# Two-batch decoder layer with cross-attention and a routed gated feed-forward

A Trainium2 kernel in raw Bass, and a series of changes to it. Each change is traced through the code, then its result is given.

The kernel is written per engine with explicit semaphores: the tensor engine projects, scores and multiplies, the vector engine reduces and normalizes, the scalar engine does exponentials and PSUM copies, the Pool engine does small elementwise work, and the sync and scalar queues load data. After a prelude, the tensor, scalar and vector engines walk the same `STEPS` loop, in which score n runs at step n, and unit u's exponentials and value products at steps u + `E_LAG` and u + `PV_LAG`. `bank_orders` numbers the uses of the two `ring` pairs by the scores and `num_den`, and the side uses of `y_bank` and `ring[0]`. `ring_full`, `ring_free`, `side_full` and `side_free` count those uses, so count k + 1 stands for place k as long as the signals come in the numbered order. Queries and keys are split into three bf16 parts, and the row maximum is subtracted through extra packed rows before the exponential.

## The inputs

The reference program's inputs, by name, type and shape:

~~~text
x: float32 [2, 256, 128]
ctx_1024: float32 [2, 512, 128]
L0_attn_router_w: float32 [1, 128]
L0_attn_router_b: float32 [1]
L0_attn_wq: float32 [256, 128]
L0_attn_wk: float32 [256, 128]
L0_attn_wv: float32 [256, 128]
L0_xattn_Wq: float32 [16, 128, 8]
L0_xattn_bq: float32 [16, 8]
L0_xattn_Wk: float32 [16, 128, 8]
L0_xattn_bk: float32 [16, 8]
L0_xattn_Wv: float32 [16, 128, 8]
L0_xattn_bv: float32 [16, 8]
L0_xattn_Wo: float32 [128, 128]
L0_xattn_bo: float32 [128]
L0_ffn_Wg_s: float32 [256, 128]
L0_ffn_Wu_s: float32 [256, 128]
L0_ffn_Wd_s: float32 [128, 256]
L0_ffn_Wg: float32 [8, 256, 128]
L0_ffn_Wu: float32 [8, 256, 128]
L0_ffn_Wd: float32 [8, 128, 256]
L0_ffn_Wr: float32 [8, 128]
L0_ffn_rb: float32 [8]
~~~

## The kernel

This version passes the check below.

~~~python
import numpy as np
import concourse.bass as bass
from concourse import mybir
from contextlib import ExitStack
F32 = mybir.dt.float32
BF16 = mybir.dt.bfloat16
F32R = mybir.dt.float32r
ALU = mybir.AluOpType
ACT = mybir.ActivationFunctionType
AX = mybir.AxisListType
P = 128
B, T, S, D = 2, 256, 512, 128
H, DH = 16, 8
INNER, EXPERTS = 256, 8
FFNS = EXPERTS + 1
TT, SC, IC = T // P, S // P, INNER // P
KEEP = T // 2
EPS = 1e-5
SCALE = 1.0 / float(np.sqrt(DH))
BF16_ONES = float(np.array([0x3F803F80], np.uint32).view(np.float32)[0])
Q_PART = [0, 0, 0, 1, 1, 2]
K_PART = [0, 1, 2, 0, 1, 0]
SLOTS, MAX_ROW, PACK = len(Q_PART), 64, 96
GROUPS = 4
UNITS = B * GROUPS * SC
E_LAG, PV_LAG = 8, 9
MAX_LAG = 1
LATE = ((31, 33, 35, 36), (UNITS + PV_LAG, UNITS + PV_LAG + 2, UNITS + PV_LAG + 4, UNITS + PV_LAG + 5))
ROUTE_AT = (39, UNITS + PV_LAG + 8)
def plan():
    extras, experts = {6: [("x1T", 1)], 8: [("q", 1)], 11: [("v", 1)]}, {}
    for g in range(B * GROUPS):
        extras.setdefault(GROUPS * (g + 1) + MAX_LAG, []).append(("max_rows", g))
    for b in range(B):
        for n, kind in zip(LATE[b], ("num_den", "attn_out", "x2T", "logits")):
            extras.setdefault(n, []).append((kind, b))
    first = UNITS + PV_LAG
    for f in range(B * FFNS):
        experts[first + f] = f
    return extras, experts, first + B * FFNS
EXTRAS, EXPERT_AT, STEPS = plan()
def bank_orders():
    ring, side = [], [("x1T", 0), ("q", 0)]
    for n in range(STEPS):
        ring += [("score", n)] if n < B * H else []
        for item in EXTRAS.get(n, []):
            (ring if item[0] == "num_den" else side).append(item)
    places, user = {}, [0, 0]
    for k, item in enumerate(ring):
        pair = k % 2 if item != ("num_den", 1) else 0
        places[item] = (k, pair, user[pair])
        user[pair] = k + 1
    return places, {item: k for k, item in enumerate(side)}
def decoder_layer(nc, x_rows, x_flip, row_router, ctx_t, wq_bq, wk_bk, wv, wo_wr, bv_bo_br, w_gate, w_up, w_down, out):
    ctx = ExitStack()
    with ctx:
        def sb(name, shape, dt=F32):
            return ctx.enter_context(nc.sbuf_tensor(name, shape, dt))
        def sem(name):
            return ctx.enter_context(nc.semaphore(name))
        x_sb = sb("x_sb", [P, B * TT, D])
        flip_sb = sb("flip_sb", [P, B * TT, D])
        row_sb = sb("row_sb", [P, D + 1])
        rw_w, rw_b = row_sb[:, 0:D], row_sb[:, D:D + 1]
        ctx_sb = sb("ctx_sb", [P, B * S])
        wqb_sb, wkb_sb = sb("wqb_sb", [P, P + 1]), sb("wkb_sb", [P, P + 1])
        wq_sb, bq_sb, wk_sb, bk_sb = wqb_sb[:, 0:P], wqb_sb[:, P:P + 1], wkb_sb[:, 0:P], wkb_sb[:, P:P + 1]
        wv_sb = sb("wv_sb", [P, H * DH])
        wor_sb = sb("wor_sb", [P, D + EXPERTS])
        wo_sb, wr_sb = wor_sb[:, 0:D], wor_sb[:, D:D + EXPERTS]
        bias_sb = sb("bias_sb", [P, 2 * D + EXPERTS])
        bv_sb, bo_sb, br_sb = bias_sb[:, 0:D], bias_sb[:, D:2 * D], bias_sb[:, 2 * D:2 * D + EXPERTS]
        wg_sb = sb("wg_sb", [P, FFNS, INNER])
        wu_sb = sb("wu_sb", [P, FFNS, INNER])
        wd_sb = sb("wd_sb", [P, FFNS, IC, D])
        wg_hi, wg_lo, wu_hi, wu_lo = (sb(n, [P, FFNS, INNER], F32R) for n in ("wg_hi", "wg_lo", "wu_hi", "wu_lo"))
        ident = sb("ident", [P, P])
        ident_b = sb("ident_b", [P, P], BF16)
        earlier = sb("earlier", [P, TT, T])
        earlier8 = sb("earlier8", [P, TT, EXPERTS, EXPERTS])
        all_one = sb("all_one", [P, T])
        pick = sb("pick", [P, 2, 2, P])
        neg_half = sb("neg_half", [P, TT])
        inv_e = sb("inv_e", [P, TT, EXPERTS])
        warm = sb("warm", [P, 1])
        rw = sb("rw", [P, B * TT])
        rw_wide = sb("rw_wide", [P, B * TT, P])
        rw_dot, above, ties, rank, kept = (sb(n, [P, B * TT]) for n in ("rw_dot", "above", "ties", "rank", "kept"))
        stats = sb("stats", [P, B * TT, 6])
        moments = sb("moments", [P, B * TT, 2])
        var_eps, rstd = sb("var_eps", [P, B * TT]), sb("rstd", [P, B * TT])
        pre_ln = sb("pre_ln", [P, B * TT, D])
        x1 = sb("x1", [P, B * TT, D])
        x1_bo = sb("x1_bo", [P, B * TT, D])
        x1t = sb("x1t", [P, B, T])
        k_part = sb("k_part", [P, B, 3, S], BF16)
        k_rest = sb("k_rest", [P, B, S])
        q_part = sb("q_part", [P, B, 3, T], BF16)
        q_rest = sb("q_rest", [P, B, T])
        k_pack = sb("k_pack", [PACK, B, H, S], BF16)
        q_pack = sb("q_pack", [PACK, B, H, T], BF16)
        v_aug = sb("v_aug", [P, B, SC, H, 32])
        neg_max = sb("neg_max", [P, B * GROUPS, TT, GROUPS])
        max_rest = sb("max_rest", [P, TT, GROUPS])
        max_part = sb("max_part", [P, 2, TT, 3, GROUPS], BF16)
        max_t = sb("max_t", [3 * GROUPS, 2, T], BF16)
        probs = sb("probs", [P, 3, GROUPS, T])
        junk = probs[:, :, :, :].rearrange("p s j t -> p (s j) t")
        o_sb = sb("o_sb", [P, 2, T])
        inv_den = sb("inv_den", [P, T])
        ht = sb("ht", [P, T])
        x2 = sb("x2", [P, B * TT, D])
        x2t = sb("x2t", [P, B, T])
        x2t_hi, x2t_lo = sb("x2t_hi", [P, B, T], F32R), sb("x2t_lo", [P, B, T], F32R)
        logits = sb("logits", [P, TT, EXPERTS])
        e_neg = sb("e_neg", [P, TT, EXPERTS])
        e_one = sb("e_one", [P, TT, EXPERTS])
        prob = sb("prob", [P, TT, EXPERTS])
        beat = sb("beat", [P, TT, EXPERTS, EXPERTS])
        tie8 = sb("tie8", [P, TT, EXPERTS, EXPERTS])
        rank8 = sb("rank8", [P, TT, EXPERTS])
        top2 = sb("top2", [P, TT, EXPERTS])
        weight = sb("weight", [P, B, TT, EXPERTS])
        silu = sb("silu", [P, 2, IC * T])
        scaled = sb("scaled", [P, 2, TT * D])
        hidden = sb("hidden", [P, 2, IC, T])
        out_sb = x1
        ring = [ctx.enter_context(nc.psum_tensor(f"ring{i}", [P, 2, 512], F32)) for i in range(2)]
        e_bank = [ctx.enter_context(nc.psum_tensor(f"e_bank{i}", [P, 512], F32)) for i in range(2)]
        o_bank, y_bank = (ctx.enter_context(nc.psum_tensor(n, [P, 512], F32)) for n in ("o_bank", "y_bank"))
        g_bank, u_bank = ring[1][:, 0, :], ring[1][:, 1, :]
        ld = {n: sem("ld_" + n) for n in ("row", "x0", "x1", "flip0", "flip1", "ctx0", "ctx1", "wk", "wv", "wq", "wo",
                                          "bias", "wg", "wu", "wd")}
        consts = sem("consts")
        pads = sem("pads")
        v_blank = sem("v_blank")
        q0_pad = sem("q0_pad")
        rw_ready, rw_rows, ready_to_warm = sem("rw_ready"), sem("rw_rows"), sem("ready_to_warm")
        ring_full, ring_free = sem("ring_full"), sem("ring_free")
        side_full, side_free = sem("side_full"), sem("side_free")
        k_full, v_full = sem("k_full"), sem("v_full")
        k1_ready, k_rest_ready, k2_ready, k3_ready = (sem(n) for n in ("k1", "k_rest_r", "k2", "k3"))
        q1_ready, q2_ready, q3_ready = (sem(n) for n in ("q1", "q2", "q3"))
        v_ready = sem("v_ready")
        var_ready, rstd_ready = sem("var_ready"), sem("rstd_ready")
        x1_ready, x1_bo_ready = sem("x1_ready"), sem("x1_bo_ready")
        packed = [sem(f"packed{b}") for b in range(B)]
        parts_ready = sem("parts_ready")
        max_in = [sem(f"max_in{g}") for g in range(B * GROUPS)]
        e_full, exp_done, pv_done, o_moved = sem("e_full"), sem("exp_done"), sem("pv_done"), sem("o_moved")
        x2_ready, x2t_split, e_neg_ready = sem("x2_ready"), sem("x2t_split"), sem("e_neg_ready")
        w_hi, w_lo = sem("w_hi"), sem("w_lo")
        g_full, u_full, y_full = sem("g_full"), sem("u_full"), sem("y_full")
        silu_done, hidden_ready, y_free = (sem(n) for n in ("silu_done", "hidden_ready", "y_free"))
        scaled_ready, added, weights_ready = sem("scaled_ready"), sem("added"), sem("weights_ready")
        out_ready, stored = sem("out_ready"), sem("stored")
        dve_step, pool_step = sem("dve_step"), sem("pool_step")
        places, side_place = bank_orders()
        place = {item: k for item, (k, _, _) in places.items()}
        def side_bank(item):
            return ring[0][:, 1, :] if item[0] in ("attn_out", "x2T", "logits") and item[1] == 1 else y_bank
        def ring_pair(item):
            return ring[places[item][1]]
        block = ctx.enter_context(nc.Block())
        @block.sync
        def _(sp):
            def load(name, dst, src):
                sp.dma_start(dst, src).then_inc(ld[name], 16)
            load("row", row_sb[:, :], row_router.to_broadcast([P, D + 1]))
            load("x0", x_sb[:, 0:TT, :], x_rows[:, 0:TT, :])
            load("flip0", flip_sb[:, 0:TT, :], x_flip[:, 0:TT, :])
            load("x1", x_sb[:, TT:, :], x_rows[:, TT:, :])
            load("wq", wqb_sb[:, :], wq_bq)
            load("flip1", flip_sb[:, TT:, :], x_flip[:, TT:, :])
            def pack_k(b):
                for n, part in sorted(enumerate(K_PART), key=lambda x: x[1]):
                    sp.wait_ge((k1_ready, k2_ready, k3_ready)[part], b + 1)
                    if n == 0:
                        sp.wait_ge(pads, 2 * b + 1)
                    sp.dma_start(k_pack[DH * n:DH * (n + 1), b, :, :], k_part[:, b, part, :]).then_inc(packed[b], 16)
            def pack_q(b):
                for n, part in enumerate(Q_PART):
                    sp.wait_ge((q1_ready, q2_ready, q3_ready)[part], b + 1)
                    if n == 0:
                        sp.wait_ge(q0_pad if b == 0 else pads, 1 if b == 0 else 2)
                    sp.dma_start(q_pack[DH * n:DH * (n + 1), b, :, :], q_part[:, b, part, :]).then_inc(packed[b], 16)
            pack_k(0)
            pack_q(0)
            load("wg", wg_sb[:, :, :], w_gate)
            load("wu", wu_sb[:, :, :], w_up)
            for g in range(B * GROUPS):
                b, i = divmod(g, GROUPS)
                sp.wait_ge(side_free, side_place[("max_rows", g)] + 1)
                sp.dma_start(q_pack[MAX_ROW:MAX_ROW + 3, b, i:H:GROUPS, :],
                             max_t[:, g % 2, :]).then_inc(max_in[g], 16)
                if g == 0:
                    pack_k(1)
                if g == 1:
                    pack_q(1)
                if g == 2:
                    load("wd", wd_sb[:, :, :, :], w_down)
            out_v = out.rearrange("b (t p) d -> p (b t) d", p=P)
            for b in range(B):
                sp.wait_ge(out_ready, b + 1)
                sp.dma_start(out_v[:, TT * b:TT * b + TT, :], out_sb[:, TT * b:TT * b + TT, :]).then_inc(stored, 16)
            sp.wait_ge(stored, 16 * B)
        @block.gpsimd
        def _(pool):
            steps = [0]
            def link(ins):
                steps[0] += 1
                ins.then_inc(pool_step, 1)
                pool.wait_ge(pool_step, steps[0])
            nc.gpsimd.memset(ident[:, :], 0.0)
            nc.gpsimd.memset(earlier[:, :, :], 1.0)
            link(nc.gpsimd.memset(neg_half[:, :], -0.5))
            nc.gpsimd.affine_select(out=ident[:, :], in_=ident[:, :], compare_op=ALU.not_equal, fill=1.0, base=0,
                                    pattern=[[-1, P]], channel_multiplier=1).then_inc(consts, 1)
            nc.gpsimd.affine_select(out=earlier[:, :, :], in_=earlier[:, :, :], compare_op=ALU.is_gt, fill=0.0,
                                    base=0, pattern=[[P, TT], [-1, T]], channel_multiplier=1).then_inc(consts, 1)
            pool.wait_ge(consts, 2)
            nc.gpsimd.memset(k_pack[:, 0, :, :].rearrange("p h s -> p (h s)").bitcast(F32), BF16_ONES).then_inc(pads, 1)
            def power(k, lo, n=TT):
                pool.wait_ge(var_ready, k + 1)
                nc.gpsimd.tensor_tensor(rstd[:, lo:lo + n], var_eps[:, lo:lo + n], neg_half[:, 0:n],
                                        ALU.pow).then_inc(rstd_ready, 1)
            nc.gpsimd.memset(q_pack[:, 1, :, :].rearrange("p h s -> p (h s)").bitcast(F32), 0.0).then_inc(pads, 1)
            power(0, 0)
            nc.gpsimd.tensor_copy(ident_b[:, :], ident[:, :]).then_inc(consts, 1)
            link(nc.gpsimd.memset(v_aug[:, :, :, :, :], 0.0))
            v_heads = v_aug[:, :, :, :, :].rearrange("p b c (h a) w -> p (b c h) a w", a=2)
            for a in range(2):
                nc.gpsimd.memset(v_heads[:, :, a, 16 + DH * a:16 + DH * (a + 1)], 1.0).then_inc(v_blank, 1)
            power(1, TT)
            nc.gpsimd.memset(k_pack[:, 1, :, :].rearrange("p h s -> p (h s)").bitcast(F32), BF16_ONES).then_inc(pads, 1)
            nc.gpsimd.memset(inv_e[:, :, :], float(np.exp(-1.0)))
            nc.gpsimd.memset(earlier8[:, :, :, :], 1.0)
            link(nc.gpsimd.memset(pick[:, :, :, :], 0.0))
            for part in range(2):
                for pair in range(2):
                    v = pick[:, part, pair, :].rearrange("p (j c) -> p j c", j=4)[:, :, 16 * pair:16 * pair + 16]
                    nc.gpsimd.affine_select(out=v, in_=v, compare_op=ALU.not_equal, fill=1.0, base=-16 * part,
                                            pattern=[[-32, 4], [-1, 16]], channel_multiplier=1).then_inc(consts, 1)
            nc.gpsimd.affine_select(out=earlier8[:, :, :, :], in_=earlier8[:, :, :, :], compare_op=ALU.is_gt, fill=0.0,
                                    base=0, pattern=[[0, TT], [1, EXPERTS], [-1, EXPERTS]],
                                    channel_multiplier=0).then_inc(consts, 1)
            pool.wait_ge(ld["bias"], 16)
            for b in range(B):
                pool.wait_ge(x1_ready, b + 1)
                for t in range(TT * b, TT * b + TT):
                    last = nc.gpsimd.tensor_tensor(x1_bo[:, t, :], x1[:, t, :], bo_sb, ALU.add)
                last.then_inc(x1_bo_ready, 1)
            def split_weights(k):
                pool.wait_ge(w_hi, k + 1)
                w, hi, lo = ((wg_sb, wg_hi, wg_lo), (wu_sb, wu_hi, wu_lo))[k % 2]
                e = slice(3 * (k // 2), 3 * (k // 2) + 3)
                nc.gpsimd.tensor_tensor(lo[:, e, :], w[:, e, :], hi[:, e, :].bitcast(F32), ALU.subtract).then_inc(w_lo, 1)
            def max_parts(g):
                part = max_part[:, g % 2, :, :, :]
                pool.wait_ge(ring_free, place[("score", GROUPS * (g + 1) - 1)] + 1)
                if g >= 2:
                    pool.wait_ge(side_full, side_place[("max_rows", g - 2)] + 1)
                link(nc.gpsimd.tensor_copy(part[:, :, 0, :], neg_max[:, g, :, :]))
                link(nc.gpsimd.tensor_tensor(max_rest[:, :, :], neg_max[:, g, :, :], part[:, :, 0, :], ALU.subtract))
                link(nc.gpsimd.tensor_copy(part[:, :, 1, :], max_rest[:, :, :]))
                nc.gpsimd.tensor_tensor(part[:, :, 2, :], max_rest[:, :, :], part[:, :, 1, :],
                                        ALU.subtract).then_inc(parts_ready, 1)
            def exp_logits(b, t):
                pool.wait_ge(side_free, side_place[("logits", b)] + 1)
                nc.gpsimd.tensor_tensor(e_neg[:, t, :], inv_e[:, t, :], logits[:, t, :], ALU.pow).then_inc(e_neg_ready, 1)
            for g in range(B * GROUPS):
                max_parts(g)
                if g < 3:
                    split_weights(2 * g)
                    split_weights(2 * g + 1)
            power(2, 0)
            for t in range(TT):
                exp_logits(0, t)
            for f in range(B * FFNS):
                b, e = divmod(f, FFNS)
                if f == 2:
                    power(3, TT)
                if e == FFNS - 1:
                    power(2 + B + b, TT * b)
                    continue
                m = f - b
                pool.wait_ge(scaled_ready, m + 1)
                if m:
                    pool.wait_ge(added, m)
                x2_b = x2[:, TT * b:TT * b + TT, :].rearrange("p t d -> p (t d)")
                nc.gpsimd.tensor_tensor(x2_b, x2_b, scaled[:, m % 2, :], ALU.add).then_inc(added, 1)
                if f in (5, 6):
                    exp_logits(1, f - 5)
        @block.scalar
        def _(act):
            def load(name, dst, src):
                act.dma_start(dst, src).then_inc(ld[name], 16)
            load("ctx0", ctx_sb[:, 0:S], ctx_t[:, 0:S])
            load("wk", wkb_sb[:, :], wk_bk)
            load("ctx1", ctx_sb[:, S:2 * S], ctx_t[:, S:2 * S])
            load("wv", wv_sb[:, :], wv)
            load("bias", bias_sb[:, :], bv_bo_br.to_broadcast([P, 2 * D + EXPERTS]))
            load("wo", wor_sb[:, :], wo_wr)
            act.wait_ge(ready_to_warm, 1)
            nc.scalar.activation(warm[:, :], warm[:, :], ACT.Exp)
            def k1_of(b):
                act.wait_ge(k_full, b + 1)
                nc.scalar.activation(k_part[:, b, 0, :], (g_bank, u_bank)[b][:, 0:S], ACT.Identity,
                                     bias=bk_sb).then_inc(k1_ready, 1)
            def k2_of(b):
                act.wait_ge(k_rest_ready, b + 1)
                nc.scalar.copy(k_part[:, b, 1, :], k_rest[:, b, :]).then_inc(k2_ready, 1)
            def q1_of(b):
                act.wait_ge(side_full, side_place[("q", b)] + 1)
                nc.scalar.activation(q_part[:, b, 0, :], side_bank(("q", b))[:, 0:T], ACT.Identity,
                                     bias=bq_sb).then_inc(q1_ready, 1)
            def q2_of(b):
                act.wait_ge(side_free, side_place[("q", b)] + 1)
                nc.scalar.copy(q_part[:, b, 1, :], q_rest[:, b, :]).then_inc(q2_ready, 1)
            k1_of(0)
            k1_of(1)
            k2_of(0)
            q1_of(0)
            q2_of(0)
            k2_of(1)
            def scale_rows(f):
                b, e = divmod(f, FFNS)
                if e == FFNS - 1:
                    return
                act.wait_ge(y_full, f + 1)
                m = f - b
                if m >= 2:
                    act.wait_ge(added, m - 1)
                if e == 0:
                    nc.scalar.copy(scaled[:, m % 2, :], y_bank[:, 0:TT * D]).then_inc(scaled_ready, 1)
                else:
                    if e == 1:
                        act.wait_ge(weights_ready, b + 1)
                    for t in range(TT):
                        last = nc.scalar.activation(scaled[:, m % 2, D * t:D * t + D], y_bank[:, D * t:D * t + D],
                                                    ACT.Copy, scale=weight[:, b, t, e - 1:e])
                    last.then_inc(scaled_ready, 1)
            for n in range(STEPS):
                v = n - PV_LAG - 1
                if 0 <= v < UNITS and v % 8 == 7:
                    act.wait_ge(pv_done, v + 1)
                    if v // 8 == 2:
                        act.wait_ge(ring_full, place[("num_den", 0)] + 1)
                    nc.scalar.copy(o_sb[:, v // 8 % 2, :], o_bank[:, 0:T]).then_inc(o_moved, 1)
                u = n - E_LAG
                if 0 <= u < UNITS:
                    if u >= 3:
                        act.wait_ge(pv_done, u - 2)
                    for half in range(2):
                        act.wait_ge(e_full, 2 * u + half + 1)
                        nc.scalar.activation(probs[:, u % 3, 2 * half:2 * half + 2, :],
                                             e_bank[half][:, :].rearrange("p (j t) -> p j t", j=2), ACT.Exp,
                                             scale=SCALE).then_inc(exp_done, 1)
                if ("q", 1) in EXTRAS.get(n, []):
                    q1_of(1)
                    q2_of(1)
                for kind, k in EXTRAS.get(n, []):
                    if kind == "max_rows":
                        act.wait_ge(side_full, side_place[("max_rows", k)] + 1)
                        if k >= 2:
                            act.wait_ge(max_in[k - 2], 16)
                        nc.scalar.copy(max_t[:, k % 2, :],
                                       y_bank[0:3 * GROUPS, 0:T // 2].bitcast(BF16)).then_inc(side_free, 1)
                if 4 <= n < 10:
                    k = n - 4
                    w, hi, name = ((wg_sb, wg_hi, "wg"), (wu_sb, wu_hi, "wu"))[k % 2]
                    e = slice(3 * (k // 2), 3 * (k // 2) + 3)
                    if k < 2:
                        act.wait_ge(ld[name], 16)
                    nc.scalar.copy(hi[:, e, :], w[:, e, :]).then_inc(w_hi, 1)
                if n in EXPERT_AT:
                    f = EXPERT_AT[n]
                    act.wait_ge(g_full, f + 1)
                    nc.scalar.activation(silu[:, f % 2, :], g_bank[:, :], ACT.Silu).then_inc(silu_done, 1)
                    if f >= 1:
                        scale_rows(f - 1)
        @block.vector
        def _(dve):
            steps = [0]
            def link(ins):
                steps[0] += 1
                ins.then_inc(dve_step, 1)
                dve.wait_ge(dve_step, steps[0])
            def from_ring(item):
                dve.wait_ge(ring_full, place[item] + 1)
                return ring_pair(item)
            def from_side(item):
                dve.wait_ge(side_full, side_place[item] + 1)
                return side_bank(item)
            def emptied(item):
                dve.wait_ge(side_free, side_place[item] + 1)
            def moments_of(src, lo, k):
                for t in range(lo, lo + TT):
                    last = nc.vector.bn_stats(stats[:, t, :], src[:, t, :])
                link(last)
                for t in range(lo, lo + TT):
                    last = nc.vector.bn_aggr(moments[:, t, :], stats[:, t, :])
                link(last)
                nc.vector.tensor_scalar(var_eps[:, lo:lo + TT], moments[:, lo:lo + TT, 1], EPS, None,
                                        ALU.add).then_inc(var_ready, 1)
            def normalize(dst, src, lo, k, signal, value):
                dve.wait_ge(rstd_ready, k + 1)
                for t in range(lo, lo + TT):
                    last = nc.vector.tensor_scalar(dst[:, t, :], src[:, t, :], moments[:, t, 0:1], rstd[:, t:t + 1],
                                                   ALU.subtract, ALU.mult)
                last.then_inc(signal, 1)
            nc.vector.memset(warm[:, :], 0.0).then_inc(ready_to_warm, 1)
            nc.vector.memset(all_one[:, :], 1.0)
            nc.vector.memset(q_pack[:, 0, :, :].rearrange("p h s -> p (h s)").bitcast(F32), 0.0).then_inc(q0_pad, 1)
            def row_weights(b):
                dve.wait_ge(ld[f"x{b}"], 16)
                lo = TT * b
                if b == 0:
                    dve.wait_ge(ld["row"], 16)
                for t in range(lo, lo + TT):
                    last = nc.vector.tensor_tensor_reduce(junk[:, t, 0:D], x_sb[:, t, :], rw_w, 1.0, 0.0, ALU.mult,
                                                          ALU.add, rw_dot[:, t:t + 1])
                link(last)
                link(nc.vector.tensor_scalar(rw[:, lo:lo + TT], rw_dot[:, lo:lo + TT], rw_b, None, ALU.add))
                for t in range(lo, lo + TT):
                    last = nc.vector.tensor_scalar(rw_wide[:, t, :], all_one[:, 0:P], rw[:, t:t + 1], None, ALU.mult)
                last.then_inc(rw_ready, 1)
            def k_rest_of(b):
                dve.wait_ge(k1_ready, b + 1)
                nc.vector.scalar_tensor_tensor(out=k_rest[:, b, :], in0=(g_bank, u_bank)[b][:, 0:S], scalar=bk_sb,
                                               in1=k_part[:, b, 0, :], op0=ALU.add,
                                               op1=ALU.subtract).then_inc(k_rest_ready, 1)
            def k3_of(b):
                dve.wait_ge(k2_ready, b + 1)
                nc.vector.tensor_tensor(k_part[:, b, 2, :], k_rest[:, b, :], k_part[:, b, 1, :],
                                        ALU.subtract).then_inc(k3_ready, 1)
            def q_rest_of(b):
                rows = from_side(("q", b))
                dve.wait_ge(q1_ready, b + 1)
                nc.vector.scalar_tensor_tensor(out=q_rest[:, b, :], in0=rows[:, 0:T], scalar=bq_sb,
                                               in1=q_part[:, b, 0, :], op0=ALU.add,
                                               op1=ALU.subtract).then_inc(side_free, 1)
            def q3_of(b):
                dve.wait_ge(q2_ready, b + 1)
                nc.vector.tensor_tensor(q_part[:, b, 2, :], q_rest[:, b, :], q_part[:, b, 1, :],
                                        ALU.subtract).then_inc(q3_ready, 1)
            def v_of(b):
                src = o_bank if b == 0 else from_side(("v", 1))
                if b == 0:
                    dve.wait_ge(v_full, 1)
                    dve.wait_ge(ld["bias"], 16)
                    dve.wait_ge(v_blank, 2)
                src = src[:, :].rearrange("p (c h a k) -> p c h a k", c=SC, a=2, k=DH)
                dst = v_aug[:, b, :, :, :].rearrange("p c (h a) w -> p c h a w", a=2)
                bias = bv_sb.rearrange("p (h a k) -> p h a k", a=2, k=DH)
                for a in range(2):
                    last = nc.vector.tensor_tensor(dst[:, :, :, a, DH * a:DH * (a + 1)], src[:, :, :, a, :],
                                                   bias[:, :, a, :].unsqueeze(1).to_broadcast([P, SC, H // 2, DH]), ALU.add)
                last.then_inc(v_ready if b == 0 else side_free, 1)
            def rank_rows(b):
                lo = TT * b
                if b == 0:
                    dve.wait_ge(consts, 2)
                dve.wait_ge(rw_rows, b + 1)
                rows = e_bank[0][:, T * b:T * b + T]
                for t in range(TT):
                    nc.vector.scalar_tensor_tensor(out=junk[:, 2 * (lo + t), :], in0=rows, scalar=rw[:, lo + t:lo + t + 1],
                                                   in1=all_one[:, :], op0=ALU.is_gt, op1=ALU.mult,
                                                   accum_out=above[:, lo + t:lo + t + 1])
                    last = nc.vector.scalar_tensor_tensor(out=junk[:, 2 * (lo + t) + 1, :], in0=rows, scalar=rw[:, lo + t:lo + t + 1],
                                                          in1=earlier[:, t, :], op0=ALU.is_equal, op1=ALU.mult,
                                                          accum_out=ties[:, lo + t:lo + t + 1])
                link(last)
                link(nc.vector.tensor_tensor(rank[:, lo:lo + TT], above[:, lo:lo + TT], ties[:, lo:lo + TT], ALU.add))
                link(nc.vector.tensor_scalar(kept[:, lo:lo + TT], rank[:, lo:lo + TT], KEEP - 0.5, None, ALU.is_lt))
            def residual_1(b):
                dve.wait_ge(ld[f"flip{b}"], 16)
                for t in range(TT * b, TT * b + TT):
                    last = nc.vector.scalar_tensor_tensor(out=pre_ln[:, t, :], in0=flip_sb[:, t, :], scalar=kept[:, t:t + 1],
                                                          in1=x_sb[:, t, :], op0=ALU.mult, op1=ALU.add)
                link(last)
            def copy_x1t(b):
                rows = from_side(("x1T", b))
                nc.vector.tensor_copy(x1t[:, b, :], rows[:, 0:T]).then_inc(side_free, 1)
            row_weights(0)
            rank_rows(0)
            residual_1(0)
            moments_of(pre_ln, 0, 0)
            k_rest_of(0)
            normalize(x1, pre_ln, 0, 0, x1_ready, 1)
            k3_of(0)
            copy_x1t(0)
            row_weights(1)
            k_rest_of(1)
            q_rest_of(0)
            q3_of(0)
            rank_rows(1)
            residual_1(1)
            moments_of(pre_ln, TT, 1)
            def x1_of_1():
                normalize(x1, pre_ln, TT, 1, x1_ready, 2)
            chores = {0: [x1_of_1], 4: [lambda: v_of(0)], 5: [lambda: k3_of(1)], 10: [lambda: q3_of(1)],
                      ROUTE_AT[0]: [lambda: route(0)], ROUTE_AT[1]: [lambda: route(1)],
                      LATE[0][0]: [lambda: divide(0)], LATE[1][0] + 1: [lambda: divide(1)],
                      LATE[0][1] + 1: [lambda: x2_of(0)], LATE[1][1] + 1: [lambda: x2_of(1)],
                      UNITS + PV_LAG + FFNS + 1: [lambda: out_of(0)]}
            def num_den(b):
                rows = from_ring(("num_den", b))
                nc.vector.reciprocal(inv_den[:, 0:T // 2], rows[:, 1, 0:T // 2])
            def divide(b):
                rows = ring_pair(("num_den", b))
                link(nc.vector.reciprocal(inv_den[:, T // 2:], rows[:, 1, T // 2:T]))
                nc.vector.tensor_tensor(ht[:, :], rows[:, 0, 0:T], inv_den[:, :], ALU.mult).then_inc(ring_free, 1)
            def attn_out(b):
                rows = from_side(("attn_out", b))
                lo = TT * b
                dve.wait_ge(x1_bo_ready, b + 1)
                nc.vector.tensor_tensor(pre_ln[:, lo:lo + TT, :], rows[:, 0:T].rearrange("p (t d) -> p t d", t=TT),
                                        x1_bo[:, lo:lo + TT, :], ALU.add).then_inc(side_free, 1)
                emptied(("attn_out", b))
                moments_of(pre_ln, lo, 2 + b)
            def x2_of(b):
                normalize(x2, pre_ln, TT * b, 2 + b, x2_ready, b + 1)
            def x2T(b):
                rows = from_side(("x2T", b))
                nc.vector.tensor_copy(x2t_hi[:, b, :], rows[:, 0:T])
                nc.vector.tensor_copy(x2t[:, b, :], rows[:, 0:T]).then_inc(side_free, 1)
                emptied(("x2T", b))
                nc.vector.tensor_tensor(x2t_lo[:, b, :], x2t[:, b, :], x2t_hi[:, b, :].bitcast(F32),
                                        ALU.subtract).then_inc(x2t_split, 1)
            def add_router_bias(b):
                rows = from_side(("logits", b))
                for t in range(TT):
                    last = nc.vector.tensor_tensor(logits[:, t, :], rows[:, EXPERTS * t:EXPERTS * (t + 1)], br_sb[:, :], ALU.add)
                last.then_inc(side_free, 1)
            def route(b):
                shape = [P, TT, EXPERTS, EXPERTS]
                dve.wait_ge(e_neg_ready, TT * (b + 1))
                link(nc.vector.tensor_scalar(e_one[:, :, :], e_neg[:, :, :], 1.0, None, ALU.add))
                link(nc.vector.reciprocal(prob[:, :, :], e_one[:, :, :]))
                rival = prob[:, :, :].unsqueeze(2).to_broadcast(shape)
                own = prob[:, :, :].unsqueeze(3).to_broadcast(shape)
                nc.vector.tensor_tensor(beat[:, :, :, :], rival, own, ALU.is_gt)
                link(nc.vector.tensor_tensor(tie8[:, :, :, :], rival, own, ALU.is_equal))
                if b == 0:
                    dve.wait_ge(consts, 8)
                link(nc.vector.tensor_tensor(tie8[:, :, :, :], tie8[:, :, :, :], earlier8[:, :, :, :], ALU.mult))
                link(nc.vector.tensor_tensor(beat[:, :, :, :], beat[:, :, :, :], tie8[:, :, :, :], ALU.add))
                link(nc.vector.tensor_reduce(rank8[:, :, :], beat[:, :, :, :], AX.X, ALU.add))
                link(nc.vector.tensor_scalar(top2[:, :, :], rank8[:, :, :], 1.5, None, ALU.is_lt))
                nc.vector.tensor_tensor(weight[:, b, :, :], prob[:, :, :], top2[:, :, :], ALU.mult).then_inc(weights_ready, 1)
            def finish(b):
                f = FFNS * (b + 1) - 1
                dve.wait_ge(y_full, f + 1)
                dve.wait_ge(added, EXPERTS * (b + 1))
                if b == 0:
                    dve.wait_ge(weights_ready, 1)
                for t in range(TT):
                    last = nc.vector.scalar_tensor_tensor(
                        out=pre_ln[:, TT * b + t, :], in0=y_bank[:, D * t:D * (t + 1)],
                        scalar=weight[:, b, t, EXPERTS - 1:EXPERTS], in1=x2[:, TT * b + t, :], op0=ALU.mult, op1=ALU.add)
                last.then_inc(y_free, 1)
                dve.wait_ge(y_free, b + 1)
                moments_of(pre_ln, TT * b, 2 + B + b)
            def out_of(b):
                normalize(out_sb, pre_ln, TT * b, 2 + B + b, out_ready, b + 1)
            for n in range(STEPS):
                if n < B * H:
                    dve.wait_ge(ring_full, place[("score", n)] + 1)
                    nc.vector.tensor_reduce(neg_max[:, n // GROUPS, :, n % GROUPS], ring_pair(("score", n))[:, :, :], AX.X,
                                            ALU.max, negate=True).then_inc(ring_free, 1)
                if n in EXPERT_AT:
                    f = EXPERT_AT[n]
                    dve.wait_ge(u_full, f + 1)
                    dve.wait_ge(silu_done, f + 1)
                    if f >= 2:
                        dve.wait_ge(y_full, f - 1)
                    nc.vector.tensor_tensor(hidden[:, f % 2, :, :].rearrange("p c t -> p (c t)"), u_bank[:, :], silu[:, f % 2, :],
                                            ALU.mult).then_inc(hidden_ready, 1)
                    if f == FFNS:
                        finish(0)
                for kind, k in EXTRAS.get(n, []):
                    if kind != "max_rows":
                        {"num_den": num_den, "attn_out": attn_out, "x2T": x2T, "logits": add_router_bias,
                         "x1T": copy_x1t, "q": q_rest_of, "v": v_of}[kind](k)
                for chore in chores.get(n, []):
                    chore()
            finish(1)
            out_of(1)
        @block.tensor
        def _(pe):
            def ring_bank(item):
                _, pair, free = places[item]
                if free:
                    pe.wait_ge(ring_free, free)
                return ring[pair]
            def k_proj(b):
                pe.wait_ge(ld[f"ctx{b}"], 16)
                if b == 0:
                    pe.wait_ge(ld["wk"], 16)
                nc.tensor.matmul((g_bank, u_bank)[b][:, 0:S], wk_sb, ctx_sb[:, S * b:S * b + S],
                                 start=True, stop=True).then_inc(k_full, 1)
            def v_proj(b):
                dst = o_bank if b == 0 else to_side(("v", 1))
                if b == 0:
                    pe.wait_ge(ld["wv"], 16)
                for c in range(SC):
                    last = nc.tensor.matmul(dst[:, P * c:P * c + P], ctx_sb[:, S * b + P * c:S * b + P * c + P],
                                            wv_sb[:, :], start=True, stop=True)
                last.then_inc(v_full if b == 0 else side_full, 1)
            def to_side(item):
                if side_place[item]:
                    pe.wait_ge(side_free, side_place[item])
                return side_bank(item)
            def transposed(item, src, ready, value):
                dst = to_side(item)
                pe.wait_ge(ready, value)
                for t in range(TT):
                    last = nc.tensor.transpose(dst[:, P * t:P * t + P], src(t), ident[:, :])
                last.then_inc(side_full, 1)
            def q_proj(b):
                dst = to_side(("q", b))
                if b == 0:
                    pe.wait_ge(ld["wq"], 16)
                pe.wait_ge(side_free, side_place[("x1T", b)] + 1)
                nc.tensor.matmul(dst[:, 0:T], wq_sb, x1t[:, b, :], start=True, stop=True).then_inc(side_full, 1)
            def spread_rows(b):
                if b == 0:
                    pe.wait_ge(consts, 1)
                pe.wait_ge(rw_ready, b + 1)
                for t in range(TT):
                    last = nc.tensor.transpose(e_bank[0][:, T * b + P * t:T * b + P * t + P], rw_wide[:, TT * b + t, :], ident[:, :])
                last.then_inc(rw_rows, 1)
            def x1T(b):
                transposed(("x1T", b), lambda t: x1[:, TT * b + t, :], x1_ready, b + 1)
            spread_rows(0)
            k_proj(0)
            k_proj(1)
            v_proj(0)
            x1T(0)
            q_proj(0)
            spread_rows(1)
            def scores(n):
                dst = ring_bank(("score", n))
                if n == 0:
                    pe.wait_ge(k_rest_ready, 2)
                b, i, j = n // H, n // GROUPS % GROUPS, n % GROUPS
                h = GROUPS * j + i
                for t in range(TT):
                    last = nc.tensor.matmul(dst[:, t, :], q_pack[:, b, h, P * t:P * t + P],
                                            k_pack[:, b, h, :], start=True, stop=True)
                last.then_inc(ring_full, 1)
            def scores_t(u):
                b, i, c = u // (GROUPS * SC), u // SC % GROUPS, u % SC
                if u == 0:
                    pe.wait_ge(var_ready, B)
                if c == 0:
                    pe.wait_ge(max_in[GROUPS * b + i], 16)
                for half in range(2):
                    if u >= 1:
                        pe.wait_ge(exp_done, 2 * (u - 1) + half + 1)
                    for jj in range(2):
                        h = GROUPS * (2 * half + jj) + i
                        last = nc.tensor.matmul(e_bank[half][:, T * jj:T * jj + T], k_pack[:, b, h, P * c:P * c + P],
                                                q_pack[:, b, h, :], start=True, stop=True)
                    last.then_inc(e_full, 1)
            def p_v(u):
                b, i, c = u // (GROUPS * SC), u // SC % GROUPS, u % SC
                pe.wait_ge(exp_done, 2 * u + 2)
                if u == 0:
                    pe.wait_ge(v_ready, 1)
                if u == GROUPS * SC:
                    pe.wait_ge(side_free, side_place[("v", 1)] + 1)
                if u % 8 == 0 and u:
                    pe.wait_ge(o_moved, u // 8)
                for j in range(4):
                    last = nc.tensor.matmul(o_bank[32 * j:32 * j + 32, 0:T], v_aug[:, b, c, GROUPS * j + i, :],
                                            probs[:, u % 3, j, :], start=(u % 8 == 0), stop=(u % 8 == 7),
                                            tile_position=(0, 32 * j))
                last.then_inc(pv_done, 1)
            def max_rows(g):
                dst = to_side(("max_rows", g))
                pe.wait_ge(parts_ready, g + 1)
                if g == 0:
                    pe.wait_ge(consts, 3)
                for t in range(TT):
                    last = nc.tensor.transpose(dst[0:3 * GROUPS, 64 * t:64 * t + 64].bitcast(BF16),
                                               max_part[:, g % 2, t, :, :].rearrange("p a j -> p (a j)"), ident_b[:, :])
                last.then_inc(side_full, 1)
            def num_den(b):
                dst = ring_bank(("num_den", b))
                if b == 0:
                    pe.wait_ge(consts, 7)
                pe.wait_ge(o_moved, 2 * b + 2)
                for part in range(2):
                    for pair in range(2):
                        last = nc.tensor.matmul(dst[:, part, 0:T], pick[:, part, pair, :], o_sb[:, pair, :],
                                                start=(pair == 0), stop=(pair == 1))
                last.then_inc(ring_full, 1)
            def attn_out(b):
                dst = to_side(("attn_out", b))
                if b == 0:
                    pe.wait_ge(ld["wo"], 16)
                pe.wait_ge(ring_free, place[("num_den", b)] + 1)
                for t in range(TT):
                    last = nc.tensor.matmul(dst[:, D * t:D * t + D], ht[:, P * t:P * t + P], wo_sb, start=True, stop=True)
                last.then_inc(side_full, 1)
            def x2T(b):
                transposed(("x2T", b), lambda t: x2[:, TT * b + t, :], x2_ready, b + 1)
            def router(b):
                dst = to_side(("logits", b))
                pe.wait_ge(side_free, side_place[("x2T", b)] + 1)
                for t in range(TT):
                    last = nc.tensor.matmul(dst[:, EXPERTS * t:EXPERTS * (t + 1)], x2t[:, b, P * t:P * t + P], wr_sb,
                                            start=True, stop=True)
                last.then_inc(side_full, 1)
            def up(f):
                b, e = divmod(f, FFNS)
                if f == 0:
                    pe.wait_ge(w_lo, 6)
                    pe.wait_ge(ring_free, place[("score", B * H - 1)] + 1)
                pe.wait_ge(x2t_split, b + 1)
                for hi, lo, dst, full, used in ((wg_hi, wg_lo, g_bank, g_full, silu_done),
                                                (wu_hi, wu_lo, u_bank, u_full, hidden_ready)):
                    if f >= 1:
                        pe.wait_ge(used, f)
                    for c in range(IC):
                        col = slice(P * c, P * c + P)
                        for k, (w, x) in enumerate(((hi, x2t_hi), (hi, x2t_lo), (lo, x2t_hi))):
                            last = nc.tensor.matmul(dst[:, T * c:T * c + T], w[:, e, col], x[:, b, :],
                                                    start=(k == 0), stop=(k == 2))
                    last.then_inc(full, 1)
            def down(f):
                e = f % FFNS
                pe.wait_ge(hidden_ready, f + 1)
                if f == 0:
                    pe.wait_ge(ld["wd"], 16)
                    pe.wait_ge(side_free, side_place[("attn_out", 1)])
                elif e == 0:
                    pe.wait_ge(y_free, f // FFNS)
                else:
                    pe.wait_ge(scaled_ready, f - f // FFNS)
                for t in range(TT):
                    for c in range(IC):
                        last = nc.tensor.matmul(y_bank[:, D * t:D * t + D], hidden[:, f % 2, c, P * t:P * t + P],
                                                wd_sb[:, e, c, :], start=(c == 0), stop=(c == IC - 1))
                last.then_inc(y_full, 1)
            for n in range(STEPS):
                if n == 0:
                    pe.wait_ge(packed[0], 16 * 2 * SLOTS)
                if n == H:
                    pe.wait_ge(packed[1], 16 * 2 * SLOTS)
                if n < B * H:
                    scores(n)
                if 0 <= n - E_LAG < UNITS:
                    scores_t(n - E_LAG)
                if 0 <= n - PV_LAG < UNITS:
                    p_v(n - PV_LAG)
                if n in EXPERT_AT:
                    up(EXPERT_AT[n])
                for kind, k in EXTRAS.get(n, []):
                    {"max_rows": max_rows, "num_den": num_den, "attn_out": attn_out, "x2T": x2T, "logits": router,
                     "x1T": x1T, "q": q_proj, "v": v_proj}[kind](k)
                if EXPERT_AT.get(n, 0) >= 1:
                    down(EXPERT_AT[n] - 1)
            down(B * FFNS - 1)
def kernel(x, ctx_1024, L0_attn_router_w, L0_attn_router_b, L0_attn_wq, L0_attn_wk, L0_attn_wv, L0_xattn_Wq, L0_xattn_bq,
           L0_xattn_Wk, L0_xattn_bk, L0_xattn_Wv, L0_xattn_bv, L0_xattn_Wo, L0_xattn_bo, L0_ffn_Wg_s, L0_ffn_Wu_s,
           L0_ffn_Wd_s, L0_ffn_Wg, L0_ffn_Wu, L0_ffn_Wd, L0_ffn_Wr, L0_ffn_rb):
    import concourse.bacc as bacc
    from concourse.bass_utils import run_bass_kernel_spmd
    a = np.asarray
    def rows(v):
        return a(v).reshape(B * TT, P, D).transpose(1, 0, 2)
    def by_width(w):
        return a(w).transpose(1, 2, 0).reshape(D, DH * H)
    up = [np.concatenate([a(s)[None], a(w)]) for s, w in
          ((L0_ffn_Wg_s, L0_ffn_Wg), (L0_ffn_Wu_s, L0_ffn_Wu), (L0_ffn_Wd_s, L0_ffn_Wd))]
    arrays = {
        "x_rows": rows(x),
        "x_flip": rows(a(x)[:, ::-1]),
        "row_router": np.concatenate([a(L0_attn_router_w).reshape(1, D), a(L0_attn_router_b).reshape(1, 1)], 1),
        "ctx_t": a(ctx_1024).reshape(B * S, D).T,
        "wq_bq": np.concatenate([by_width(L0_xattn_Wq), a(L0_xattn_bq).T.reshape(P, 1)], 1),
        "wk_bk": np.concatenate([by_width(L0_xattn_Wk), a(L0_xattn_bk).T.reshape(P, 1)], 1),
        "wv": a(L0_xattn_Wv).transpose(1, 0, 2).reshape(D, H * DH),
        "wo_wr": np.concatenate([a(L0_xattn_Wo), a(L0_ffn_Wr).T], 1),
        "bv_bo_br": np.concatenate([a(L0_xattn_bv).ravel(), a(L0_xattn_bo), a(L0_ffn_rb)])[None],
        "w_gate": up[0].transpose(2, 0, 1),
        "w_up": up[1].transpose(2, 0, 1),
        "w_down": up[2].reshape(FFNS, D, IC, P).transpose(3, 0, 2, 1),
    }
    arrays = {f"{n}_dram": np.ascontiguousarray(v) for n, v in arrays.items()}
    nc = bacc.Bacc("TRN2", target_bir_lowering=False, num_devices=1)
    args = [nc.dram_tensor(n, v.shape, mybir.dt.from_np(v.dtype), kind="ExternalInput").ap() for n, v in arrays.items()]
    args.append(nc.dram_tensor("out_dram", (B, T, D), F32, kind="ExternalOutput").ap())
    decoder_layer(nc, *args)
    result = run_bass_kernel_spmd(nc, [arrays], core_ids=[0])
    return result.results[0]["out_dram"]
~~~

## The check

Each version is built for the chip and then run in the instruction-level simulator with its race detector on. The run must end, and the outputs must be finite and agree with the reference within bounds. A version can fail by a data race (a PSUM bank conflict among them), a semaphore race, a deadlock, NaN or inf, wrong values, a read of memory that it has not written, or a refusal by the build. The simulator fills memory that was never written with NaN and refuses most reads of bytes that still belong to an earlier tile.

## Change 1, to the kernel above

~~~diff
--- before.py
+++ after.py
@@ -456,7 +456,7 @@
                 for a in range(2):
                     last = nc.vector.tensor_tensor(dst[:, :, :, a, DH * a:DH * (a + 1)], src[:, :, :, a, :],
                                                    bias[:, :, a, :].unsqueeze(1).to_broadcast([P, SC, H // 2, DH]), ALU.add)
-                last.then_inc(v_ready if b == 0 else side_free, 1)
+                last.then_inc(v_ready, 1)
             def rank_rows(b):
                 lo = TT * b
                 if b == 0:
@@ -499,7 +499,7 @@
             moments_of(pre_ln, TT, 1)
             def x1_of_1():
                 normalize(x1, pre_ln, TT, 1, x1_ready, 2)
-            chores = {0: [x1_of_1], 4: [lambda: v_of(0)], 5: [lambda: k3_of(1)], 10: [lambda: q3_of(1)],
+            chores = {0: [x1_of_1], 1: [lambda: k3_of(1)], 2: [lambda: v_of(0)], 4: [lambda: q3_of(1)], 6: [lambda: v_of(1)],
                       ROUTE_AT[0]: [lambda: route(0)], ROUTE_AT[1]: [lambda: route(1)],
                       LATE[0][0]: [lambda: divide(0)], LATE[1][0] + 1: [lambda: divide(1)],
                       LATE[0][1] + 1: [lambda: x2_of(0)], LATE[1][1] + 1: [lambda: x2_of(1)],
~~~

The change makes `v_of` raise `v_ready` for both batches, adds `v_of(1)` to the chores at step 6, and moves `v_of(0)`, `k3_of(1)` and `q3_of(1)` to earlier steps. Two things are to be checked: whether `side_free` still reaches every count that waits on `("v", 1)`, and whether the waits in `q3_of(1)` and `v_of(1)` can be met at their new steps.

`bank_orders` gives `("v", 1)` side place 6, since `EXTRAS` still lists it at step 11. `last.then_inc(v_ready, 1)` no longer raises `side_free` for that place, so the releases of places 0 to 5 leave the count at 6. `max_rows(2)`, place 7, needs 7 at tensor step 13, and `p_v(16)` needs the same 7. That blocks, but only from step 13 on.

The vector engine stops earlier. At step 4 it reduces score 4, taking `ring_free` to 5, then enters `q3_of(1)`, which waits for `q2_ready` 2. That comes from `q2_of(1)`, which the scalar engine runs at step 8, after waiting there for `e_full` 1 from `scores_t(0)`. The tensor engine reaches `scores_t(0)` only past `scores(7)`, which needs `ring_free` 6: the reduction at vector step 5.

The circle is closed. Behind it `max_parts(1)` waits for `ring_free` 8 and the sync engine for `side_free` 6. `v_of(1)` at step 6, which wants the `side_full` 7 of step 11, is never reached.

Verdict: it deadlocks.

Result: the version deadlocked.

~~~text
DeadlockException: Deadlock detected!
simulate(): machine quiescent with 38 timeline(s) still parked — deadlock:
  core 0 I-102: parked on SemWait { wait: SyncWait { sync_type: semaphore, id: 125, ant_name: Some("side_free"), wait_mode: sem_ge_imm, wait_value: Some(6), wait_reg: None }, receive_overhead_ns: 0 }
  core 0 I-1061: parked on DeviceAcquire { device: Engine { engine: PE, component: WAIT_STAGE }, role: OTHER, parts: DeviceParts { mask: 65535, mode: 0 } }
  core 0 I-1061: parked on SemWait { wait: SyncWait { sync_type: semaphore, id: 123, ant_name: Some("ring_free"), wait_mode: sem_ge_imm, wait_value: Some(6), wait_reg: None }, receive_overhead_ns: 29 }
  core 0 I-1062: parked on DeviceAcquire { device: Engine { engine: PE, component: WAIT_STAGE }, role: OTHER, parts: DeviceParts { mask: 65535, mode: 0 } }
[cut]
~~~

## Change 2, to the kernel above

~~~diff
--- before.py
+++ after.py
@@ -25,10 +25,10 @@
 UNITS = B * GROUPS * SC
 E_LAG, PV_LAG = 8, 9
 MAX_LAG = 1
-LATE = ((31, 33, 35, 36), (UNITS + PV_LAG, UNITS + PV_LAG + 2, UNITS + PV_LAG + 4, UNITS + PV_LAG + 5))
+LATE = ((27, 30, 32, 35), (UNITS + PV_LAG, UNITS + PV_LAG + 2, UNITS + PV_LAG + 4, UNITS + PV_LAG + 5))
 ROUTE_AT = (39, UNITS + PV_LAG + 8)
 def plan():
-    extras, experts = {6: [("x1T", 1)], 8: [("q", 1)], 11: [("v", 1)]}, {}
+    extras, experts = {1: [("x1T", 1)], 3: [("q", 1)]}, {}
     for g in range(B * GROUPS):
         extras.setdefault(GROUPS * (g + 1) + MAX_LAG, []).append(("max_rows", g))
     for b in range(B):
@@ -273,7 +273,8 @@
                 if g < 3:
                     split_weights(2 * g)
                     split_weights(2 * g + 1)
-            power(2, 0)
+                if g == 6:
+                    power(2, 0)
             for t in range(TT):
                 exp_logits(0, t)
             for f in range(B * FFNS):
@@ -344,8 +345,6 @@
                 v = n - PV_LAG - 1
                 if 0 <= v < UNITS and v % 8 == 7:
                     act.wait_ge(pv_done, v + 1)
-                    if v // 8 == 2:
-                        act.wait_ge(ring_full, place[("num_den", 0)] + 1)
                     nc.scalar.copy(o_sb[:, v // 8 % 2, :], o_bank[:, 0:T]).then_inc(o_moved, 1)
                 u = n - E_LAG
                 if 0 <= u < UNITS:
@@ -445,18 +444,17 @@
                 nc.vector.tensor_tensor(q_part[:, b, 2, :], q_rest[:, b, :], q_part[:, b, 1, :],
                                         ALU.subtract).then_inc(q3_ready, 1)
             def v_of(b):
-                src = o_bank if b == 0 else from_side(("v", 1))
-                if b == 0:
-                    dve.wait_ge(v_full, 1)
+                dve.wait_ge(v_full, b + 1)
+                if b == 0:
                     dve.wait_ge(ld["bias"], 16)
                     dve.wait_ge(v_blank, 2)
-                src = src[:, :].rearrange("p (c h a k) -> p c h a k", c=SC, a=2, k=DH)
+                src = (o_bank, e_bank[1])[b][:, :].rearrange("p (c h a k) -> p c h a k", c=SC, a=2, k=DH)
                 dst = v_aug[:, b, :, :, :].rearrange("p c (h a) w -> p c h a w", a=2)
                 bias = bv_sb.rearrange("p (h a k) -> p h a k", a=2, k=DH)
                 for a in range(2):
                     last = nc.vector.tensor_tensor(dst[:, :, :, a, DH * a:DH * (a + 1)], src[:, :, :, a, :],
                                                    bias[:, :, a, :].unsqueeze(1).to_broadcast([P, SC, H // 2, DH]), ALU.add)
-                last.then_inc(v_ready if b == 0 else side_free, 1)
+                last.then_inc(v_ready, 1)
             def rank_rows(b):
                 lo = TT * b
                 if b == 0:
@@ -499,9 +497,9 @@
             moments_of(pre_ln, TT, 1)
             def x1_of_1():
                 normalize(x1, pre_ln, TT, 1, x1_ready, 2)
-            chores = {0: [x1_of_1], 4: [lambda: v_of(0)], 5: [lambda: k3_of(1)], 10: [lambda: q3_of(1)],
+            chores = {0: [x1_of_1], 1: [lambda: k3_of(1)], 2: [lambda: v_of(0)], 4: [lambda: q3_of(1)], 6: [lambda: v_of(1)],
                       ROUTE_AT[0]: [lambda: route(0)], ROUTE_AT[1]: [lambda: route(1)],
-                      LATE[0][0]: [lambda: divide(0)], LATE[1][0] + 1: [lambda: divide(1)],
+                      LATE[0][0] + 1: [lambda: divide(0)], LATE[1][0] + 1: [lambda: divide(1)],
                       LATE[0][1] + 1: [lambda: x2_of(0)], LATE[1][1] + 1: [lambda: x2_of(1)],
                       UNITS + PV_LAG + FFNS + 1: [lambda: out_of(0)]}
             def num_den(b):
@@ -582,7 +580,7 @@
                 for kind, k in EXTRAS.get(n, []):
                     if kind != "max_rows":
                         {"num_den": num_den, "attn_out": attn_out, "x2T": x2T, "logits": add_router_bias,
-                         "x1T": copy_x1t, "q": q_rest_of, "v": v_of}[kind](k)
+                         "x1T": copy_x1t, "q": q_rest_of}[kind](k)
                 for chore in chores.get(n, []):
                     chore()
             finish(1)
@@ -601,13 +599,12 @@
                 nc.tensor.matmul((g_bank, u_bank)[b][:, 0:S], wk_sb, ctx_sb[:, S * b:S * b + S],
                                  start=True, stop=True).then_inc(k_full, 1)
             def v_proj(b):
-                dst = o_bank if b == 0 else to_side(("v", 1))
                 if b == 0:
                     pe.wait_ge(ld["wv"], 16)
                 for c in range(SC):
-                    last = nc.tensor.matmul(dst[:, P * c:P * c + P], ctx_sb[:, S * b + P * c:S * b + P * c + P],
+                    last = nc.tensor.matmul((o_bank, e_bank[1])[b][:, P * c:P * c + P], ctx_sb[:, S * b + P * c:S * b + P * c + P],
                                             wv_sb[:, :], start=True, stop=True)
-                last.then_inc(v_full if b == 0 else side_full, 1)
+                last.then_inc(v_full, 1)
             def to_side(item):
                 if side_place[item]:
                     pe.wait_ge(side_free, side_place[item])
@@ -637,6 +634,7 @@
             k_proj(0)
             k_proj(1)
             v_proj(0)
+            v_proj(1)
             x1T(0)
             q_proj(0)
             spread_rows(1)
@@ -653,7 +651,7 @@
             def scores_t(u):
                 b, i, c = u // (GROUPS * SC), u // SC % GROUPS, u % SC
                 if u == 0:
-                    pe.wait_ge(var_ready, B)
+                    pe.wait_ge(v_ready, B)
                 if c == 0:
                     pe.wait_ge(max_in[GROUPS * b + i], 16)
                 for half in range(2):
@@ -667,10 +665,6 @@
             def p_v(u):
                 b, i, c = u // (GROUPS * SC), u // SC % GROUPS, u % SC
                 pe.wait_ge(exp_done, 2 * u + 2)
-                if u == 0:
-                    pe.wait_ge(v_ready, 1)
-                if u == GROUPS * SC:
-                    pe.wait_ge(side_free, side_place[("v", 1)] + 1)
                 if u % 8 == 0 and u:
                     pe.wait_ge(o_moved, u // 8)
                 for j in range(4):
@@ -760,7 +754,7 @@
                     up(EXPERT_AT[n])
                 for kind, k in EXTRAS.get(n, []):
                     {"max_rows": max_rows, "num_den": num_den, "attn_out": attn_out, "x2T": x2T, "logits": router,
-                     "x1T": x1T, "q": q_proj, "v": v_proj}[kind](k)
+                     "x1T": x1T, "q": q_proj}[kind](k)
                 if EXPERT_AT.get(n, 0) >= 1:
                     down(EXPERT_AT[n] - 1)
             down(B * FFNS - 1)
~~~

The change projects batch 1's values early into `e_bank[1]`, moves batch 0's late steps forward with `divide(0)` at `LATE[0][0] + 1`, and drops a `ring_full` wait before `o_sb` is rewritten. Two things are to be checked: whether `num_den(0)` has read `o_sb` before its first half is overwritten, and whether `ring_free` rises in the order that `places` assigns to `("num_den", 0)` and the scores.

`num_den(0)` reads both halves of `o_sb` at tensor step 27, behind `pe.wait_ge(o_moved, 2 * b + 2)`. Half 0 is rewritten after unit 23: the scalar copy waits for `pv_done` 24, raised by `p_v(23)` at tensor step 32. The Trainium skill, page "TensorE: Matmul & The Clock Gate", states that matmuls start and complete in program order. That count therefore implies that `num_den(0)` has finished with `o_sb`, and this place holds.

`places` gives scores 0 to 27 the places 0 to 27, `("num_den", 0)` place 28 on `ring[0]`, score 28 place 29 on `ring[1]` and score 29 place 30 on `ring[0]`. Score 29 waits for `ring_free` 29, meant as the release of place 28.

The vector engine raises 28 at step 27. At step 28 the reduction of score 28 raises 29, and only then does the chore `divide(0)` run. Its reciprocal of `rows[:, 1, T // 2:T]` can still be reading `ring[0]` when count 29 lets `scores(29)` write that pair. Nothing orders the two on that bank.

Verdict: it fails with a data race.

Result: the version failed with a data race.

~~~text
PsumBankConflict: PSUM bank conflict (core 0): PE WRITE(ring0) and the earlier DVE READ(ring0) both use PSUM bank 1, partitions 0-31, and nothing orders them: the earlier instruction is DVE instruction #92 and engine PE is only synchronized with DVE instructions through #91. Two engines may not access one 2048-byte PSUM bank within the same 32-partition quadrant at the same time, reads included and whether or not their bytes overlap (here partitions 0-127 on DVE and 0-127 on PE): the bank is one single-ported RAM per partition and the hardware does not arbitrate. On trn2 the NEFF runs to completion and NRT reports TRAINIUM_NC_ERROR_TYPE_PSUM_COLLISION (NRT_EXEC_COMPLETED_WITH_ERR, code 1004), a colliding read can return corrupted data and a colliding Activation or DVE write is mostly dropped; measured for every pairing of a PE write, an Activation read or write and a DVE read or write in one block, clean across quadrants and across banks. Order the two with a semaphore wait, or put them on different banks. (neuron-cc's scheduler fences such pairs, in a pass concourse does not run; Tile serializes the accesses to each PSUM bank.)
[cut]
~~~

## Change 3, to the kernel above

~~~diff
--- before.py
+++ after.py
@@ -25,10 +25,10 @@
 UNITS = B * GROUPS * SC
 E_LAG, PV_LAG = 8, 9
 MAX_LAG = 1
-LATE = ((31, 33, 35, 36), (UNITS + PV_LAG, UNITS + PV_LAG + 2, UNITS + PV_LAG + 4, UNITS + PV_LAG + 5))
+LATE = ((27, 30, 32, 35), (UNITS + PV_LAG, UNITS + PV_LAG + 2, UNITS + PV_LAG + 4, UNITS + PV_LAG + 5))
 ROUTE_AT = (39, UNITS + PV_LAG + 8)
 def plan():
-    extras, experts = {6: [("x1T", 1)], 8: [("q", 1)], 11: [("v", 1)]}, {}
+    extras, experts = {1: [("x1T", 1)], 3: [("q", 1)]}, {}
     for g in range(B * GROUPS):
         extras.setdefault(GROUPS * (g + 1) + MAX_LAG, []).append(("max_rows", g))
     for b in range(B):
@@ -273,7 +273,8 @@
                 if g < 3:
                     split_weights(2 * g)
                     split_weights(2 * g + 1)
-            power(2, 0)
+                if g == 6:
+                    power(2, 0)
             for t in range(TT):
                 exp_logits(0, t)
             for f in range(B * FFNS):
@@ -344,8 +345,6 @@
                 v = n - PV_LAG - 1
                 if 0 <= v < UNITS and v % 8 == 7:
                     act.wait_ge(pv_done, v + 1)
-                    if v // 8 == 2:
-                        act.wait_ge(ring_full, place[("num_den", 0)] + 1)
                     nc.scalar.copy(o_sb[:, v // 8 % 2, :], o_bank[:, 0:T]).then_inc(o_moved, 1)
                 u = n - E_LAG
                 if 0 <= u < UNITS:
@@ -445,18 +444,17 @@
                 nc.vector.tensor_tensor(q_part[:, b, 2, :], q_rest[:, b, :], q_part[:, b, 1, :],
                                         ALU.subtract).then_inc(q3_ready, 1)
             def v_of(b):
-                src = o_bank if b == 0 else from_side(("v", 1))
-                if b == 0:
-                    dve.wait_ge(v_full, 1)
+                dve.wait_ge(v_full, b + 1)
+                if b == 0:
                     dve.wait_ge(ld["bias"], 16)
                     dve.wait_ge(v_blank, 2)
-                src = src[:, :].rearrange("p (c h a k) -> p c h a k", c=SC, a=2, k=DH)
+                src = (o_bank, e_bank[1])[b][:, :].rearrange("p (c h a k) -> p c h a k", c=SC, a=2, k=DH)
                 dst = v_aug[:, b, :, :, :].rearrange("p c (h a) w -> p c h a w", a=2)
                 bias = bv_sb.rearrange("p (h a k) -> p h a k", a=2, k=DH)
                 for a in range(2):
                     last = nc.vector.tensor_tensor(dst[:, :, :, a, DH * a:DH * (a + 1)], src[:, :, :, a, :],
                                                    bias[:, :, a, :].unsqueeze(1).to_broadcast([P, SC, H // 2, DH]), ALU.add)
-                last.then_inc(v_ready if b == 0 else side_free, 1)
+                last.then_inc(v_ready, 1)
             def rank_rows(b):
                 lo = TT * b
                 if b == 0:
@@ -499,7 +497,7 @@
             moments_of(pre_ln, TT, 1)
             def x1_of_1():
                 normalize(x1, pre_ln, TT, 1, x1_ready, 2)
-            chores = {0: [x1_of_1], 4: [lambda: v_of(0)], 5: [lambda: k3_of(1)], 10: [lambda: q3_of(1)],
+            chores = {0: [x1_of_1], 1: [lambda: k3_of(1)], 2: [lambda: v_of(0)], 4: [lambda: q3_of(1)], 6: [lambda: v_of(1)],
                       ROUTE_AT[0]: [lambda: route(0)], ROUTE_AT[1]: [lambda: route(1)],
                       LATE[0][0]: [lambda: divide(0)], LATE[1][0] + 1: [lambda: divide(1)],
                       LATE[0][1] + 1: [lambda: x2_of(0)], LATE[1][1] + 1: [lambda: x2_of(1)],
@@ -582,7 +580,7 @@
                 for kind, k in EXTRAS.get(n, []):
                     if kind != "max_rows":
                         {"num_den": num_den, "attn_out": attn_out, "x2T": x2T, "logits": add_router_bias,
-                         "x1T": copy_x1t, "q": q_rest_of, "v": v_of}[kind](k)
+                         "x1T": copy_x1t, "q": q_rest_of}[kind](k)
                 for chore in chores.get(n, []):
                     chore()
             finish(1)
@@ -601,13 +599,12 @@
                 nc.tensor.matmul((g_bank, u_bank)[b][:, 0:S], wk_sb, ctx_sb[:, S * b:S * b + S],
                                  start=True, stop=True).then_inc(k_full, 1)
             def v_proj(b):
-                dst = o_bank if b == 0 else to_side(("v", 1))
                 if b == 0:
                     pe.wait_ge(ld["wv"], 16)
                 for c in range(SC):
-                    last = nc.tensor.matmul(dst[:, P * c:P * c + P], ctx_sb[:, S * b + P * c:S * b + P * c + P],
+                    last = nc.tensor.matmul((o_bank, e_bank[1])[b][:, P * c:P * c + P], ctx_sb[:, S * b + P * c:S * b + P * c + P],
                                             wv_sb[:, :], start=True, stop=True)
-                last.then_inc(v_full if b == 0 else side_full, 1)
+                last.then_inc(v_full, 1)
             def to_side(item):
                 if side_place[item]:
                     pe.wait_ge(side_free, side_place[item])
@@ -637,6 +634,7 @@
             k_proj(0)
             k_proj(1)
             v_proj(0)
+            v_proj(1)
             x1T(0)
             q_proj(0)
             spread_rows(1)
@@ -653,7 +651,7 @@
             def scores_t(u):
                 b, i, c = u // (GROUPS * SC), u // SC % GROUPS, u % SC
                 if u == 0:
-                    pe.wait_ge(var_ready, B)
+                    pe.wait_ge(v_ready, B)
                 if c == 0:
                     pe.wait_ge(max_in[GROUPS * b + i], 16)
                 for half in range(2):
@@ -667,10 +665,6 @@
             def p_v(u):
                 b, i, c = u // (GROUPS * SC), u // SC % GROUPS, u % SC
                 pe.wait_ge(exp_done, 2 * u + 2)
-                if u == 0:
-                    pe.wait_ge(v_ready, 1)
-                if u == GROUPS * SC:
-                    pe.wait_ge(side_free, side_place[("v", 1)] + 1)
                 if u % 8 == 0 and u:
                     pe.wait_ge(o_moved, u // 8)
                 for j in range(4):
@@ -760,7 +754,7 @@
                     up(EXPERT_AT[n])
                 for kind, k in EXTRAS.get(n, []):
                     {"max_rows": max_rows, "num_den": num_den, "attn_out": attn_out, "x2T": x2T, "logits": router,
-                     "x1T": x1T, "q": q_proj, "v": v_proj}[kind](k)
+                     "x1T": x1T, "q": q_proj}[kind](k)
                 if EXPERT_AT.get(n, 0) >= 1:
                     down(EXPERT_AT[n] - 1)
             down(B * FFNS - 1)
~~~

The change projects batch 1's values early into `e_bank[1]`, moves batch 0's late steps forward with `divide(0)` at `LATE[0][0]`, and drops a `ring_full` wait before `o_sb` is rewritten. Two things are to be checked: whether `ring_free` rises in the order that `places` assigns to `("num_den", 0)` and the scores, and whether `num_den(0)` has read `o_sb` before its first half is overwritten.

`("num_den", 0)` takes place 28 on `ring[0]`, after scores 0 to 27; scores 28 and 29 take place 29 on `ring[1]` and place 30 on `ring[0]`. At vector step 27 the reduction of score 27 raises `ring_free` to 28, `num_den(0)` takes the first reciprocal, and the chore `divide(0)` takes the second and raises 29 with its multiply. Step 28 raises 30. Each release is its place plus one, so the waits for 29 in `scores(29)` and `attn_out(0)` both mean that multiply.

`num_den(0)` reads `o_sb` at tensor step 27. Half 0 is rewritten after `pv_done` 24, raised by `p_v(23)` at tensor step 32. By the Trainium skill, page "TensorE: Matmul & The Clock Gate", matmuls complete in program order, so the reads are over.

`v_proj(1)` fills `e_bank[1]` before the loop, `v_of(1)` reads it at vector step 6, and `scores_t(0)` waits for `v_ready` 2 before writing it. That wait also replaces the one on `var_ready` for `e_bank[0]`, since `rank_rows(1)` precedes `v_of(1)` on the vector queue. `("q", 1)` now stands at step 3, so `q2_of(1)` can satisfy `q3_of(1)` at step 4.

Verdict: it passes the check.

Result: the version passed the check.

## Change 4, on top of change 3

~~~diff
--- before.py
+++ after.py
@@ -639,19 +639,17 @@
             q_proj(0)
             spread_rows(1)
             def scores(n):
-                dst = ring_bank(("score", n))
+                ring_bank(("score", n))
                 if n == 0:
                     pe.wait_ge(k_rest_ready, 2)
                 b, i, j = n // H, n // GROUPS % GROUPS, n % GROUPS
                 h = GROUPS * j + i
                 for t in range(TT):
-                    last = nc.tensor.matmul(dst[:, t, :], q_pack[:, b, h, P * t:P * t + P],
+                    last = nc.tensor.matmul(ring_pair(("score", n))[:, t, :], q_pack[:, b, h, P * t:P * t + P],
                                             k_pack[:, b, h, :], start=True, stop=True)
                 last.then_inc(ring_full, 1)
             def scores_t(u):
                 b, i, c = u // (GROUPS * SC), u // SC % GROUPS, u % SC
-                if u == 0:
-                    pe.wait_ge(v_ready, B)
                 if c == 0:
                     pe.wait_ge(max_in[GROUPS * b + i], 16)
                 for half in range(2):
@@ -665,6 +663,8 @@
             def p_v(u):
                 b, i, c = u // (GROUPS * SC), u // SC % GROUPS, u % SC
                 pe.wait_ge(exp_done, 2 * u + 2)
+                if u == 0:
+                    pe.wait_ge(v_ready, B)
                 if u % 8 == 0 and u:
                     pe.wait_ge(o_moved, u // 8)
                 for j in range(4):
~~~

The change moves the wait on `v_ready` from `scores_t(0)` to `p_v(0)` and has `scores` name its destination through `ring_pair`. Two things are to be checked: whether `v_of(1)` has finished reading `e_bank[1]` before `scores_t(0)` writes it, and whether `scores` still waits on `ring_free` before it writes the pair that `ring_pair` returns.

`v_of(1)` reads all 512 columns of `e_bank[1]` at vector step 6, as a chore placed after the reduction of score 6, and raises `v_ready` to 2. `scores_t(0)` runs at tensor step 8, and its second half writes `e_bank[1]`. With u = 0 its only wait is `pe.wait_ge(max_in[GROUPS * b + i], 16)`. That chain leads back through `max_rows(0)` and `max_parts(0)` to `ring_free` 4 and `side_free` 4, both from vector step 3.

Earlier in step 8, `scores(8)` waits for `ring_free` 7, which is the reduction of score 6. That reduction stands just ahead of the two adds of `v_of(1)` on the vector queue, so no count held by the tensor engine covers them. The wait on `v_ready` now stands in `p_v(0)`, at tensor step 9, after the write.

In `scores`, `ring_bank(("score", n))` is still called and still runs `pe.wait_ge(ring_free, free)`; `ring_pair` returns `ring[places[item][1]]`, the same pair. That place holds, but the matmul into `e_bank[1]` and the vector reads of that bank remain unordered.

Verdict: it fails with a data race.

Result: the version failed with a data race.

~~~text
PsumBankConflict: PSUM bank conflict (core 0): PE WRITE(e_bank1) and the earlier DVE READ(e_bank1) both use PSUM bank 5, partitions 0-31, and nothing orders them: the earlier instruction is DVE instruction #68 and engine PE is only synchronized with DVE instructions through #66. Two engines may not access one 2048-byte PSUM bank within the same 32-partition quadrant at the same time, reads included and whether or not their bytes overlap (here partitions 0-127 on DVE and 0-127 on PE): the bank is one single-ported RAM per partition and the hardware does not arbitrate. On trn2 the NEFF runs to completion and NRT reports TRAINIUM_NC_ERROR_TYPE_PSUM_COLLISION (NRT_EXEC_COMPLETED_WITH_ERR, code 1004), a colliding read can return corrupted data and a colliding Activation or DVE write is mostly dropped; measured for every pairing of a PE write, an Activation read or write and a DVE read or write in one block, clean across quadrants and across banks. Order the two with a semaphore wait, or put them on different banks. (neuron-cc's scheduler fences such pairs, in a pass concourse does not run; Tile serializes the accesses to each PSUM bank.)
[cut]
~~~
